# A change to a kernel

A Trainium2 kernel in raw Bass. Each change is traced through the code before it is run; then its result is given, and at the end why.

## The inputs

From the reference program:

~~~python
kernel_name = 'mk_early_fusion_d1_tok_img768_r4_8e5db4'
~~~

The reference program's inputs, by name, type and shape:

~~~text
x: float32 [2, 3, 64, 64]
txt: float32 [2, 32, 192]
L0_tok_W0: float32 [64, 48]
L0_tok_b0: float32 [64]
L0_tok_W1: float32 [64, 192]
L0_tok_b1: float32 [64]
L0_tok_W2: float32 [64, 768]
L0_tok_b2: float32 [64]
L0_tok_Wf: float32 [192, 192]
L0_tok_bf: float32 [192]
L0_tok_idx0: int32 [4096]
L0_tok_idx1: int32 [1024]
L0_tok_idx2: int32 [256]
L0_attn_qkv_w: float32 [192, 576]
L0_attn_qkv_b: float32 [576]
L0_attn_proj_w: float32 [192, 192]
L0_attn_proj_b: float32 [192]
L0_attn_fc1_w: float32 [192, 768]
L0_attn_fc1_b: float32 [768]
L0_attn_fc2_w: float32 [768, 192]
L0_attn_fc2_b: float32 [192]
L0_attn_ln1_w: float32 [192]
L0_attn_ln1_b: float32 [192]
L0_attn_ln2_w: float32 [192]
L0_attn_ln2_b: float32 [192]
L0_ffn_gate_w: float32 [32, 192]
L0_ffn_W1: float32 [32, 192, 512]
L0_ffn_b1: float32 [32, 512]
L0_ffn_W2: float32 [32, 512, 512]
L0_ffn_b2: float32 [32, 512]
L0_ffn_W3: float32 [32, 512, 64]
L0_ffn_b3: float32 [32, 64]
L0_ffn_Wl: float32 [32, 64, 192]
L0_ffn_bl: float32 [32, 192]
~~~

## The kernel

This version passes the check below. Parts that the changes do not touch are left out, as marked.

~~~python
from contextlib import ExitStack
import concourse.bass as bass
from concourse import mybir
ALU = mybir.AluOpType
ACT = mybir.ActivationFunctionType
AX_X = mybir.AxisListType.X
F32 = mybir.dt.float32
BF16 = mybir.dt.bfloat16
I32 = mybir.dt.int32
U32 = mybir.dt.uint32
NBATCH, CH, IMG = 2, 3, 64
TXT = 32
EMB = 64
D = 192
NIMG = IMG * IMG // 16
NTOK = NIMG + TXT
HEAD = 16
HID = 768
E = 32
EHID, BOT = 512, 64
LEVELS = ((1, 5, 6), (2, 3, 24), (4, 1, 96))
TC = 96
NC = NBATCH * NTOK // TC
CPB = NTOK // TC
NT = NBATCH * NTOK
DH = D // 2
SLOTS = 128
MAXB = 2 * NT // SLOTS + E
SHARED = 11520
WBUF = 4
NUMBER, ACTIVE, SPENT, EXPERT, SLOT = range(5)
NQ = 42
GROUPS = [(4 * g, min(4, NQ - 4 * g)) for g in range(11)]
PAIRS = [(2 * i, 0 if i < 16 else 1 if i < 20 else 2) for i in range(21)]
def dram_views(a):
    x = a["x"]
    v = {}
    v["x0"] = x.rearrange("b c y (h w) -> (y h) (b c) w", h=2)
    v["x1"] = x.rearrange("b c (p i) (h w) -> h p (b c) i w", i=2, h=4)
    v["x2"] = x.rearrange("b c (p i) (h w) -> h p (b c) i w", i=4, h=8)
    v["i0"] = a["L0_tok_idx0"].rearrange("(t p g) -> p t g", t=2, p=128)
    v["i1"] = a["L0_tok_idx1"].rearrange("(p k) -> p k", k=8)
    v["i2"] = a["L0_tok_idx2"].rearrange("(p k) -> p k", k=2)
    return v
def column(ap):
    return ap.rearrange("(n o) -> n o", o=1)
def row(ap):
    return ap.rearrange("(o n) -> o n", o=1)
def fusion_kernel(nc, a, out):
    rows = nc.dram_tensor("expert_rows", [(MAXB + 3) * SLOTS, D], F32, kind="Internal").ap()
    dv = dram_views(a)
    out_chunks = out.rearrange("b (c p) d -> (b c) p d", p=TC)
    with ExitStack() as ctx:
        def sb(name, shape, dt=F32):
            return ctx.enter_context(nc.sbuf_tensor(name, shape, dt))
        def sem(name):
            return ctx.enter_context(nc.semaphore(name))
# ... lines 58 to 60 left out
            def carve(name, shape):
                n = 1
                for k in shape[1:]:
                    n *= k
                at[0] += n
                assert at[0] <= SHARED, name
                v = shared[0:shape[0], at[0] - n:at[0]]
                if len(shape) == 3:
                    return v.rearrange("p (a b) -> p a b", b=shape[2])
                return v.rearrange("p (a b c) -> p a b c", b=shape[2], c=shape[3]) if len(shape) == 4 else v
# ... lines 71 to 73 left out
        bank = [ctx.enter_context(nc.psum_tensor(f"bank{i}", [128, 512], F32)) for i in range(8)]
# ... lines 75 to 79 left out
        minus_half = sb("minus_half", [128, NC])
        hat1 = early("hat1", [128, NBATCH, NIMG]); hat2 = sb("hat2", [32, NBATCH, NIMG])
        hat_t = early("hat_t", [128, NBATCH, NIMG])
        off1 = sb("off1", [128, NBATCH]); off2 = sb("off2", [32, NBATCH])
        x0 = early("x0", [128, 6, 32]); x1 = early("x1", [128, 6, 2, 16]); x2 = early("x2", [128, 6, 4, 8])
        x1r = early("x1r", [128, 24, 8]); x2r = early("x2r", [128, 96, 2])
        idx = sb("idx", [128, NQ], I32); hi_i = sb("hi_i", [128, NQ], I32); lo_i = sb("lo_i", [128, NQ], I32)
        hi_bf = sb("hi_bf", [128, NQ], BF16); lo_f = sb("lo_f", [128, NQ])
# ... lines 88 to 97 left out
        tb = sb("tb", [EMB, 3]); bf_bc = sb("bf_bc", [TC, D])
        f0T = early("f0T", [48, 512]); f12T = early("f12T", [96, 4, 128])
        y0T = early("y0T", [EMB, 512]); y1T = sb("y1T", [EMB, 128]); y2T = sb("y2T", [EMB, 32])
        g1 = sb("g1", [128, D]); g2 = sb("g2", [32, D])
        h3 = late("h3", [TC, NC, D]); x2t = late("x2t", [TC, NC, D]); xT = late("xT", [DH + 1, 2, NT])
        h1T = late("h1T", [128, 6, NT])
        h = sb("h", [TC, NC, D]); an = sb("an", [TC, NC, D]); norm = sb("norm", [TC, NC, D])
        stats = sb("stats", [TC, NC, 6]); mv = sb("mv", [TC, NC, 2])
        var_e = sb("var_e", [TC, NC]); r1 = sb("r1", [TC, NC]); r2 = sb("r2", [TC, NC]); r12 = sb("r12", [TC, NC])
        rt = sb("rt", [TC, NC])
        qT = attn("qT", [DH, 2, NT]); oT = attn("oT", [DH + 1, 2, NT])
        qe = attn("qe", [DH, 2, NTOK]); ke = attn("ke", [TC, 2, D])
        kt = attn("kt", [TC, NC, D]); vt = attn("vt", [TC, NC, 2, DH + 1])
        kv = attn("kv", [DH, 4, DH]); ks = attn("ks", [DH, 4, DH]); ksum = sb("ksum", [DH, 4])
        den = attn("den", [DH, 2, NTOK])
        qkv_w = sb("qkv_w", [DH + 1, 2, 3 * D]); proj_w = sb("proj_w", [DH + 1, 2, D])
        fc1_w = sb("fc1_w", [DH, 2, HID]); fc2_w = sb("fc2_w", [128, 6, D])
        fc1_b = sb("fc1_b", [128, 6]); fc2_bc = sb("fc2_bc", [TC, D])
        lnw = sb("lnw", [DH, 4, 2])
        sc = routing("sc", [TC, NC, E]); sm = sb("sm", [TC, NC]); top = sb("top", [TC, NC, 8])
        topi = sb("topi", [TC, NC, 8], U32); topf = sb("topf", [TC, NC, 2]); tw = sb("tw", [TC, NC, 2])
        tws = sb("tws", [TC, NC]); oneh = routing("oneh", [TC, 2, NC, E]); sel = routing("sel", [TC, NC, E])
        cnt = routing("cnt", [TC, NC, E]); pre = routing("pre", [TC, NC + 1, E]); rank = routing("rank", [TC, NC, E])
        place = routing("place", [TC, NC, E]); placed = routing("placed", [TC, NC, E])
        dest_f = sb("dest_f", [TC, NC, 2]); dest = sb("dest", [TC, NC, 2], I32)
        blk_i = sb("blk_i", [TC, E], I32); blk = sb("blk", [TC, 2, E])
        cum = sb("cum", [TC, 2, 2, E]); before = sb("before", [TC, 2, E]); due = sb("due", [TC, E])
        part = sb("part", [128, 1]); facts = sb("facts", [TC, 4, E]); fact = sb("fact", [TC, 4])
        table = sb("table", [1, 5, TC], I32); total = sb("total", [1, 2], I32); total_f = sb("total_f", [1, 2])
        ew1 = sb("ew1", [DH + 1, WBUF, 2, EHID]); ew2 = sb("ew2", [128, WBUF, 4, EHID]); ew3 = sb("ew3", [128, WBUF, 4 * BOT])
        ewl = sb("ewl", [BOT + 1, WBUF, D]); eb2 = sb("eb2", [128, WBUF, EHID])
        zero = sb("zero", [SLOTS, D])
        bx = sb("bx", [SLOTS, D]); bxT = sb("bxT", [DH + 1, 2, SLOTS]); bh1 = sb("bh1", [SLOTS, EHID]); bh1T = sb("bh1T", [128, 4, SLOTS])
        bpre = sb("bpre", [SLOTS, EHID]); bh2 = sb("bh2", [SLOTS, EHID]); bh2T = sb("bh2T", [128, 4, SLOTS])
        bw3 = sb("bw3", [128, 4 * BOT]); bzT = sb("bzT", [BOT + 1, SLOTS]); by = sb("by", [SLOTS, D])
        base = an
        picked_y = h1T[0:TC, :, 0:2 * D].rearrange("p c (k d) -> p c k d", k=2)
        s_x = sem("x_loaded"); s_x12 = sem("x12_loaded"); s_idx = sem("idx_loaded")
        s_tw = sem("token_weights_loaded"); s_aw = sem("attn_weights_loaded"); s_txt = sem("text_loaded")
        s_id = sem("identity_built"); s_cst = sem("constants_built"); s_off = sem("hat_offsets_built")
        s_wT = sem("weights_turned"); s_wTc = sem("turned_weights_copied")
        s_hi = sem("hi_ready"); s_bc = sem("hi_spread"); s_hot = sem("hi_onehot_ready"); s_gat = sem("pair_gathered")
        s_pick = sem("pair_picked"); s_xr = sem("x_reordered"); s_hatp = sem("hat_position"); s_hat = sem("hats_built")
        s_fT = sem("features_turned"); s_fTc = sem("features_copied"); s_y = sem("levels_done"); s_yc = sem("levels_copied")
        s_g = sem("level_fused"); s_gc = sem("level_fused_copied"); s_h = sem("h_summed"); s_hc = sem("h_ready")
        s_st = sem("stats_ready"); s_r = sem("rstd_ready"); s_n = sem("normed"); s_nT = sem("normed_turned")
        s_xT = sem("xT_ready"); s_q = sem("q_done"); s_qe = sem("q_exp"); s_qc = sem("q_ready")
        s_kv = sem("kv_done"); s_ke = sem("k_exp"); s_vc = sem("v_ready"); s_kc = sem("k_ready")
        s_kvs = sem("kv_summed"); s_kvc = sem("kv_ready"); s_o = sem("attn_out"); s_oc = sem("attn_out_ready")
        s_pr = sem("proj_done"); s_x2 = sem("x2_ready"); s_base = sem("base_ready")
        s_f1 = sem("fc1_done"); s_f1c = sem("fc1_ready"); s_f2 = sem("fc2_done"); s_h3 = sem("h3_ready")
        s_lg = sem("logits_done"); s_mx = sem("logits_shifted"); s_ex = sem("exp_done"); s_sel = sem("selected")
        s_rk = sem("ranks_done"); s_sched = sem("schedule_ready"); s_bzo = sem("ones_row_set")
        s_dest = sem("row_numbers_ready"); s_fact = sem("facts_ready"); s_tab = sem("tables_spread")
        s_sc = sem("tokens_scattered"); s_xl = sem("block_loaded"); s_xt = sem("block_turned"); s_xc = sem("block_x_ready")
        s_kl = sem("expert_loaded"); s_w1 = sem("block_w1_done"); s_h1 = [sem(f"block_h1_half_{g}") for g in range(2)]
        s_t1 = sem("block_h1_turned"); s_h1T = [sem(f"block_h1T_half_{g}") for g in range(2)]
# ... lines 155 to 161 left out
        s_dc = sem("vector_chain"); s_pc = sem("pool_chain"); s_ac = sem("scalar_chain"); s_ones = sem("ones_rows")
        block = ctx.enter_context(nc.Block())
        def lookup(eng, t, at, lo, hi):
            return eng.value_load(table[0:1, t, bass.ds(at, 1)], min_val=lo, max_val=hi)
        def blocks(eng):
            return eng.value_load(total[0:1, 0:1], min_val=2, max_val=MAXB)
        def chained(eng, s):
            count = [0]
            def link(ins):
                count[0] += 1
                ins.then_inc(s, 1)
                eng.wait_ge(s, count[0])
            return link
        def load_expert(sp, k, s):
            e = lookup(sp, ACTIVE, k, 0, E - 1)
            def at(name):
                return a[name][bass.ds(e, 1)]
            sp.dma_start(ew1[0:DH, s, :, :], at("L0_ffn_W1").rearrange("o (k p) h -> p (o k) h", p=DH)).then_inc(s_ew[s], 16)
            sp.dma_start(ew1[DH:DH + 1, s, 1, :], at("L0_ffn_b1")).then_inc(s_ew[s], 16)
            sp.dma_start(ew2[:, s, :, :], at("L0_ffn_W2").rearrange("o (k p) h -> p (o k) h", p=128)).then_inc(s_ew[s], 16)
            sp.dma_start(eb2[:, s, :], at("L0_ffn_b2").to_broadcast([128, EHID])).then_inc(s_ew[s], 16)
            sp.dma_start(ew3[:, s, :].rearrange("p (k h) -> p k h", k=4),
                         at("L0_ffn_W3").rearrange("o (k p) h -> p (o k) h", p=128)).then_inc(s_ew[s], 16)
            sp.dma_start(ewl[0:BOT, s, :], at("L0_ffn_Wl").rearrange("o p h -> (o p) h")).then_inc(s_ew[s], 16)
            sp.dma_start(ewl[BOT:BOT + 1, s, :], at("L0_ffn_bl")).then_inc(s_ew[s], 16)
        @block.sync
        def _(sp):
            sp.dma_start(idx[:, 0:32].rearrange("p (t g) -> p t g", t=2), dv["i0"]).then_inc(s_idx, 16)
            sp.dma_start(idx[:, 32:40], dv["i1"]).then_inc(s_idx, 16)
            sp.dma_start(idx[:, 40:42], dv["i2"]).then_inc(s_idx, 16)
            sp.dma_start(x0[:, :, :], dv["x0"]).then_inc(s_x, 16)
            for i in range(4):
                for bc in range(6):
                    sp.dma_start(x1[i:128:4, bc, :, :], dv["x1"][i, :, bc]).then_inc(s_x12, 16)
            for i in range(8):
                for bc in range(6):
                    sp.dma_start(x2[i:128:8, bc, :, :], dv["x2"][i, :, bc]).then_inc(s_x12, 16)
            sp.wait_ge(s_zero, 1)
            sp.dma_start(rows.rearrange("(k p) d -> p k d", p=SLOTS),
                         zero[:, :].unsqueeze(1).to_broadcast([SLOTS, MAXB + 3, D])).then_inc(s_zd, 16)
            sp.wait_ge(s_sched, 1)
            rounds = sp.value_load(total[0:1, 1:2], min_val=1, max_val=E // WBUF)
            def tell_loaded(s, loads):
                sp.wait_ge(s_ew[s], loads)
                sp.nop(nofuse=True).then_inc(s_kl, 1)
            with sp.Fori(0, rounds) as i:
                for j in range(WBUF):
                    k = sp.snap(i * WBUF + j)
                    sp.wait_ge(s_wl, lookup(sp, SPENT, k, 1, MAXB + 1))
                    sp.nop(nofuse=True)
                    load_expert(sp, k, (j + 1) % WBUF)
                    if j:
                        tell_loaded(j, i * 112 + 112)
                tell_loaded(0, i * 112 + 112)
            for c in range(NC):
                sp.wait_ge(s_fin, c + 1)
                sp.dma_start(out_chunks[c], an[:, c, :]).then_inc(s_out, 16)
            sp.wait_ge(s_out, 16 * NC)
        @block.gpsimd
        def _(pool):
            link = chained(pool, s_pc)
            link(pool.memset(ident[:, :], 0.0))
            link(pool.affine_select(out=ident[:, :], in_=ident[:, :], compare_op=ALU.not_equal, fill=1.0, base=0,
                                    pattern=[[-1, 128]], channel_multiplier=1))
            pool.tensor_copy(ident_bf[:, :], ident[:, :]).then_inc(s_id, 1)
            pool.iota(neg_part[:, :], [[0, 1]], base=0, channel_multiplier=-1,
                      allow_small_or_imprecise_dtypes=True).then_inc(s_id, 1)
            pool.iota(iota_slot[:, :], [[1, E]], base=0, channel_multiplier=0,
                      allow_small_or_imprecise_dtypes=True).then_inc(s_id, 1)
            pool.iota(hat_t[:, :, :], [[0, NBATCH], [1, NIMG]], base=0, channel_multiplier=0,
                      allow_small_or_imprecise_dtypes=True).then_inc(s_off, 1)
            pool.iota(off1[:, :], [[64, NBATCH]], base=0, channel_multiplier=-1,
                      allow_small_or_imprecise_dtypes=True).then_inc(s_off, 1)
            pool.iota(off2[:, :], [[16, NBATCH]], base=0, channel_multiplier=-1,
                      allow_small_or_imprecise_dtypes=True).then_inc(s_off, 1)
            pool.memset(ones[:, :], 1.0).then_inc(s_cst, 1)
# ... lines 238 to 252 left out
            for i in range(3):
                pool.dma_start(tb[:, i:i + 1], column(a[f"L0_tok_b{i}"])).then_inc(s_tw, 16)
            pool.dma_start(bf_bc[:, :], row(a["L0_tok_bf"]).to_broadcast([TC, D])).then_inc(s_tw, 16)
            for b in range(NBATCH):
                pool.dma_start(h[TC - TXT:TC, CPB * b + CPB - 1, :], a["txt"][b]).then_inc(s_txt, 16)
            pool.dma_start(qkv_w[0:DH, :, :], a["L0_attn_qkv_w"].rearrange("(k p) n -> p k n", p=DH)).then_inc(s_aw, 16)
# ... lines 259 to 266 left out
            for k in range(6):
                pool.dma_start(fc1_b[:, k:k + 1], column(a["L0_attn_fc1_b"][k * 128:(k + 1) * 128])).then_inc(s_aw, 16)
            pool.dma_start(fc2_bc[:, :], row(a["L0_attn_fc2_b"]).to_broadcast([TC, D])).then_inc(s_aw, 16)
            pool.wait_ge(s_st, 1)
            link(pool.tensor_scalar(var_e[:, :], mv[:, :, 1], 1e-5, None, ALU.add))
            link(pool.tensor_tensor(r1[:, :], var_e[:, :], minus_half[0:TC, :], ALU.pow))
            link(pool.tensor_tensor(rt[:, :], r1[:, :], r1[:, :], ALU.mult))
            link(pool.tensor_tensor(rt[:, :], rt[:, :], mv[:, :, 1], ALU.mult))
            link(pool.tensor_scalar(rt[:, :], rt[:, :], 1e-8, None, ALU.add))
            link(pool.tensor_tensor(r2[:, :], rt[:, :], minus_half[0:TC, :], ALU.pow))
            pool.tensor_tensor(r12[:, :], r1[:, :], r2[:, :], ALU.mult).then_inc(s_r, 1)
            pool.wait_ge(s_r, 1)
            for t in (oT, xT):
# ... lines 280 to 283 left out
            pool.wait_ge(s_st, 2)
            link(pool.tensor_scalar(var_e[:, :], mv[:, :, 1], 1e-8, None, ALU.add))
            pool.tensor_tensor(r1[:, :], var_e[:, :], minus_half[0:TC, :], ALU.pow).then_inc(s_r, 1)
            pool.wait_ge(s_aw, 16 * 21)
            for c in range(NC):
                link(pool.tensor_tensor(base[:, c, :], h[:, c, :], x2t[:, c, :], ALU.add))
                pool.tensor_tensor(base[:, c, :], base[:, c, :], fc2_bc[:, :], ALU.add).then_inc(s_base, 1)
            pool.wait_ge(s_st, 3)
            link(pool.tensor_scalar(var_e[:, :], mv[:, :, 1], 1e-5, None, ALU.add))
            pool.tensor_tensor(r1[:, :], var_e[:, :], minus_half[0:TC, :], ALU.pow).then_inc(s_r, 1)
            pool.wait_ge(s_dest, 1)
            pool.wait_ge(s_zd, 16)
            for c in range(NC):
                for k in range(2):
                    pool.indirect_dma_start(out=rows[:, :], out_offset=bass.IndirectOffsetOnAxis(ap=dest[:, c, k:k + 1], axis=0),
                                            in_=norm[:, c, :], in_offset=None).then_inc(s_sc, 16)
            pool.wait_ge(s_sc, 16 * 2 * NC)
            def load_block(b1):
                pool.dma_start(bx[:, :], rows[bass.ds(b1 * SLOTS, SLOTS), :]).then_inc(s_xl, 16)
            def store_block(b1):
                pool.wait_ge(s_by, b1 + 1)
                pool.nop(nofuse=True)
                pool.dma_start(rows[bass.ds(b1 * SLOTS, SLOTS), :], by[:, :]).then_inc(s_ys, 16)
                pool.wait_ge(s_ys, b1 * 16)
                pool.nop(nofuse=True).then_inc(s_yfree, 1)
            pool.nop(nofuse=True).then_inc(s_yfree, 1)
            nb = blocks(pool)
            load_block(1)
            for b1 in (1, 2):
                pool.wait_ge(s_xt, b1)
                load_block(b1 + 1)
            with pool.Fori(1, nb) as b1:
                pool.wait_ge(s_xt, b1 + 2)
                pool.nop(nofuse=True)
                load_block(b1 + 3)
                store_block(b1)
            store_block(nb)
            for c in range(NC):
                for k in range(2):
                    pool.indirect_dma_start(out=picked_y[:, c, k, :], out_offset=None, in_=rows[:, :],
                                            in_offset=bass.IndirectOffsetOnAxis(ap=dest[:, c, k:k + 1], axis=0)
                                            ).then_inc(s_pk, 16)
        @block.vector
        def _(dve):
            link = chained(dve, s_dc)
            dve.memset(zero[:, :], 0.0).then_inc(s_zero, 1)
            dve.wait_ge(s_idx, 48)
            for (at, n), bits in zip(((0, 32), (32, 8), (40, 2)), (5, 3, 1)):
                dve.tensor_scalar(hi_i[:, at:at + n], idx[:, at:at + n], bits, None, ALU.logical_shift_right)
                last = dve.tensor_scalar(lo_i[:, at:at + n], idx[:, at:at + n], (1 << bits) - 1, None, ALU.bitwise_and)
            link(last)
            dve.tensor_copy(hi_bf[:, :], hi_i[:, :]).then_inc(s_hi, 1)
            link(dve.tensor_copy(lo_f[:, :], lo_i[:, :]))
            dve.wait_ge(s_id, 3)
            for l, (at, n) in enumerate(((0, 32), (32, 8), (40, 2))):
                w = 1 << LEVELS[l][1]
                last = dve.tensor_tensor(lo_mask[l][:, :, :], iota_lo[:, 0:w].unsqueeze(1).to_broadcast([128, n, w]),
                                         lo_f[:, at:at + n].unsqueeze(2).to_broadcast([128, n, w]), ALU.is_equal)
            link(last)
            dve.tensor_scalar(part[:, :], neg_part[:, :], -1.0, None, ALU.mult)
            dve.wait_ge(s_off, 3)
            for l, (t, n) in enumerate(((hat1, 64), (hat2, 16))):
                p = t.shape[0]
                link(dve.tensor_scalar(t[:, :, :], hat_t[0:p, :, :], n / NIMG, 0.5 * n / NIMG - 0.5, ALU.mult, ALU.add))
                dve.tensor_scalar(t[:, :, :], t[:, :, :], 0.0, float(n - 1), ALU.max, ALU.min).then_inc(s_hatp, 1)
            for i, (q, l) in enumerate(PAIRS):
                f, w = LEVELS[l][2], 1 << LEVELS[l][1]
# ... lines 351 to 353 left out
                link(dve.tensor_tensor(tmp, bank[6 + i % 2][:, 0:384].rearrange("p (k f w) -> p k f w", k=2, w=w),
                                       lo_mask[l][:, q0:q0 + 2, :].unsqueeze(2).to_broadcast([128, 2, f, w]), ALU.mult))
                dst = feat[l][:, :, :].rearrange("p b (k f) -> p k b f", f=f // 2)[:, q0:q0 + 2]
                src = picked[:, i % 2, :].rearrange("p (k b f w) -> p k b f w", k=2, b=2, w=w)
                dve.tensor_reduce(dst, src, AX_X, ALU.add).then_inc(s_pick, 1)
            dve.wait_ge(s_fT, 2)
            dve.tensor_copy(f12T[:, :, :], bank[1][0:96, :].rearrange("p (a q) -> p a q", a=4)).then_inc(s_fTc, 1)
# ... lines 361 to 375 left out
            def normalise(dst, src, scale, c):
                return dve.tensor_scalar(dst[:, c, :], src[:, c, :], mv[:, c, 0:1], scale[:, c:c + 1],
                                         ALU.subtract, ALU.mult)
            def turned(first, k_lnw):
                for k in range(2):
                    for b in range(NBATCH):
                        i = 2 * k + b
                        dve.wait_ge(s_nT, first + i + 1)
                        dst = xT[0:DH, k, b * NTOK:(b + 1) * NTOK]
                        if k_lnw is None:
                            ins = dve.tensor_copy(dst, bank[i][0:DH, 0:NTOK])
                        else:
                            ins = dve.tensor_scalar(dst, bank[i][0:DH, 0:NTOK], lnw[:, k_lnw, k:k + 1],
                                                    lnw[:, k_lnw + 1, k:k + 1], ALU.mult, ALU.add)
                        ins.then_inc(s_xT, 1)
            dve.wait_ge(s_r, 1)
# ... lines 392 to 411 left out
            kvp = bank[2][0:DH, 0:4 * (DH + 1)].rearrange("p (g n) -> p g n", g=4)
            dve.tensor_tensor(kv[:, :, :], kvp[:, :, 0:DH], heads[:, :].unsqueeze(1).to_broadcast([DH, 4, DH]), ALU.mult).then_inc(s_kvc, 1)
            link(dve.tensor_copy(ksum[:, :], kvp[:, :, DH]))
            dve.tensor_tensor(ks[:, :, :], heads[:, :].unsqueeze(1).to_broadcast([DH, 4, DH]),
                              ksum[:, :].unsqueeze(2).to_broadcast([DH, 4, DH]), ALU.mult).then_inc(s_kvc, 1)
            for i in range(4):
                b, m = i // 2, i % 2
                dve.wait_ge(s_o, i + 1)
                link(dve.reciprocal(den[:, i % 2, :], bank[6 + i % 2][0:DH, 0:NTOK]))
                dve.tensor_tensor(oT[0:DH, m, b * NTOK:(b + 1) * NTOK], bank[4 + i % 2][0:DH, 0:NTOK], den[:, i % 2, :],
                                  ALU.mult).then_inc(s_oc, 1)
            for c in range(NC):
                dve.wait_ge(s_pr, c + 1)
# ... lines 425 to 448 left out
            lg = bank[4][0:TC, 0:NC * E].rearrange("p (c e) -> p c e", c=NC)
            link(dve.tensor_reduce(sm[:, :], lg, AX_X, ALU.max))
            dve.tensor_tensor(sc[:, :, :], lg, sm[:, :].unsqueeze(2).to_broadcast([TC, NC, E]), ALU.subtract).then_inc(s_mx, 1)
            dve.wait_ge(s_ex, 1)
            link(dve.tensor_reduce(sm[:, :], sc[:, :, :], AX_X, ALU.add))
            link(dve.reciprocal(sm[:, :], sm[:, :]))
            link(dve.tensor_tensor(sc[:, :, :], sc[:, :, :], sm[:, :].unsqueeze(2).to_broadcast([TC, NC, E]), ALU.mult))
            for c in range(NC):
                last = dve.max(top[:, c, :], sc[:, c, :])
# ... lines 458 to 462 left out
            for k in range(2):
                last = dve.tensor_tensor(oneh[:, k, :, :], iota_slot[0:TC, 0:E].unsqueeze(1).to_broadcast([TC, NC, E]),
                                         topf[:, :, k:k + 1].to_broadcast([TC, NC, E]), ALU.is_equal)
            link(last)
            ins = dve.tensor_tensor(sel[:, :, :], oneh[:, 0, :, :], oneh[:, 1, :, :], ALU.add)
            ins.then_inc(s_sel, 1)
            link(dve.tensor_tensor(tws[:, :], top[:, :, 0], top[:, :, 1], ALU.add))
            link(dve.tensor_scalar(tws[:, :], tws[:, :], 1e-20, None, ALU.add))
            link(dve.reciprocal(tws[:, :], tws[:, :]))
            link(dve.tensor_tensor(tw[:, :, :], top[:, :, 0:2], tws[:, :].unsqueeze(2).to_broadcast([TC, NC, 2]), ALU.mult))
            dve.wait_ge(s_rk, 1)
            link(dve.tensor_copy(cnt[:, :, :], bank[5][0:TC, 0:NC * E].rearrange("p (c e) -> p c e", c=NC)))
            link(dve.memset(pre[:, 0, :], 0.0))
            for c in range(NC):
                link(dve.tensor_tensor(pre[:, c + 1, :], pre[:, c, :], cnt[:, c, :], ALU.add))
            link(dve.tensor_tensor(rank[:, :, :], bank[5][0:TC, NC * E:2 * NC * E].rearrange("p (c e) -> p c e", c=NC),
                                   pre[:, 0:NC, :], ALU.add))
            link(dve.tensor_scalar(due[:, :], pre[:, NC, :], float(SLOTS - 1), None, ALU.add))
            link(dve.tensor_copy(blk_i[:, :], due[:, :]))
            link(dve.tensor_scalar(blk_i[:, :], blk_i[:, :], SLOTS.bit_length() - 1, None, ALU.logical_shift_right))
            dve.tensor_scalar(blk[:, 1, :], pre[:, NC, :], 0.0, None, ALU.is_gt)
            link(dve.tensor_copy(blk[:, 0, :], blk_i[:, :]))
            link(dve.tensor_copy(cum[:, 0, :, :], blk[:, :, :]))
            at, step = 0, 1
            while step < E:
                dve.tensor_copy(cum[:, 1 - at, :, 0:step], cum[:, at, :, 0:step])
                link(dve.tensor_tensor(cum[:, 1 - at, :, step:E], cum[:, at, :, step:E], cum[:, at, :, 0:E - step], ALU.add))
                at, step = 1 - at, 2 * step
            upto = cum[:, at, :, :]
            link(dve.tensor_tensor(before[:, :, :], upto, blk[:, :, :], ALU.subtract))
            link(dve.tensor_scalar(due[:, :], before[:, 1, :], float(WBUF), None, ALU.add))
            for t, (limit, count) in enumerate(((before[:, 0, :], blk[:, 1, :]), (upto[:, 1, :], ones[0:TC, 0:E]),
                                                (due[:, :], blk[:, 0, :]), (before[:, 0, :], ones[0:TC, 0:E]))):
                last = dve.scalar_tensor_tensor(out=facts[:, t, :], in0=limit, scalar=part[0:TC, 0:1], in1=count,
                                                op0=ALU.is_le, op1=ALU.mult)
            link(last)
            link(dve.tensor_reduce(fact[:, :], facts[:, :, :], AX_X, ALU.add))
            dve.tensor_scalar(fact[:, ACTIVE:ACTIVE + 1], fact[:, ACTIVE:ACTIVE + 1], float(E - 1), None, ALU.min)
            link(dve.tensor_scalar(fact[:, SPENT:SPENT + 1], fact[:, SPENT:SPENT + 1], 1.0, None, ALU.add))
            dve.nop(nofuse=True).then_inc(s_fact, 1)
            link(dve.tensor_copy(total_f[0:1, :], upto[0:1, :, E - 1]))
            link(dve.tensor_copy(total[0:1, :], total_f[0:1, :]))
            link(dve.tensor_scalar(total_f[0:1, 1:2], total_f[0:1, 1:2], float(WBUF - 1), None, ALU.add))
            link(dve.tensor_copy(total[0:1, 1:2], total_f[0:1, 1:2]))
            link(dve.tensor_scalar(total[0:1, 1:2], total[0:1, 1:2], WBUF.bit_length() - 1, None, ALU.logical_shift_right))
            dve.wait_ge(s_tab, 1)
            link(dve.tensor_copy(table[0:1, 0:4, :], bank[6][0:1, 0:4 * TC].rearrange("p (t n) -> p t n", t=4)))
            link(dve.tensor_scalar(table[0:1, SLOT, :], table[0:1, NUMBER, :], WBUF - 1, None, ALU.bitwise_and))
            dve.nop(nofuse=True).then_inc(s_sched, 1)
            link(dve.tensor_scalar(before[:, 0, :], before[:, 0, :], 1.0, float(SLOTS), ALU.add, ALU.mult))
            link(dve.tensor_tensor(place[:, :, :], rank[:, :, :], before[:, 0, :].unsqueeze(1).to_broadcast([TC, NC, E]), ALU.add))
            for k in range(2):
                link(dve.tensor_tensor(placed[:, :, :], place[:, :, :], oneh[:, k, :, :], ALU.mult))
                link(dve.tensor_reduce(dest_f[:, :, k], placed[:, :, :], AX_X, ALU.add))
            link(dve.tensor_copy(dest[:, :, :], dest_f[:, :, :]))
            dve.nop(nofuse=True).then_inc(s_dest, 1)
            def copy_turned(dst, src, done):
                for g in range(2):
                    dve.tensor_copy(dst[:, 2 * g:2 * g + 2, :],
                                    src[:, g * 2 * SLOTS:(g + 1) * 2 * SLOTS].rearrange("p (k s) -> p k s", k=2)).then_inc(done[g], 1)
            def copy_h1(b1):
                dve.wait_ge(s_t1, b1)
                dve.nop(nofuse=True)
                copy_turned(bh1T, bank[2], s_h1T)
            def second_layers(b1, at):
                dve.wait_ge(s_w2, b1)
                slot = lookup(dve, SLOT, at, 0, WBUF - 1)
                dve.nop(nofuse=True)
                for g in range(2):
                    f = slice(g * EHID // 2, (g + 1) * EHID // 2)
                    dve.tensor_tensor(bpre[:, f], bank[1][:, f], eb2[:, bass.ds(slot, 1), f].rearrange("p o f -> p (o f)"),
                                      ALU.add).then_inc(s_pre[g], 1)
                dve.wait_ge(s_t2, b1)
                dve.nop(nofuse=True)
                copy_turned(bh2T, bank[3], s_h2T)
                e1 = lookup(dve, EXPERT, at, 1, E)
                dve.wait_ge(s_w3, b1)
                dve.nop(nofuse=True)
                dve.tensor_scalar(bzT[0:BOT, :], bank[5][0:BOT, 0:SLOTS], b3T[:, bass.ds(e1, 1)], None, ALU.add).then_inc(s_z, 1)
            nb = blocks(dve)
            copy_h1(1)
            with dve.Fori(0, nb - 1) as b:
                b1 = dve.snap(b + 1)
                second_layers(b1, b)
                copy_h1(b1 + 1)
            second_layers(nb, nb - 1)
            dve.wait_ge(s_pk, 16 * 2 * NC)
            for c in range(NC):
                link(dve.scalar_tensor_tensor(out=norm[:, c, :], in0=picked_y[:, c, 0, :], scalar=tw[:, c, 0:1],
                                              in1=h3[:, c, :], op0=ALU.mult, op1=ALU.add))
                dve.scalar_tensor_tensor(out=an[:, c, :], in0=picked_y[:, c, 1, :], scalar=tw[:, c, 1:2],
                                         in1=norm[:, c, :], op0=ALU.mult, op1=ALU.add).then_inc(s_fin, 1)
        @block.scalar
        def _(act):
            link = chained(act, s_ac)
            act.wait_ge(s_x12, 16 * 72)
            for b in range(NBATCH):
                for iy in range(2):
                    o = b * 12 + iy * 6
                    act.copy(x1r[:, o:o + 6, :].rearrange("p (x c) l -> p c x l", c=3),
                             x1[:, 3 * b:3 * b + 3, iy, :].rearrange("p c (l x) -> p c x l", x=2)).then_inc(s_xr, 1)
                for iy in range(4):
                    o = b * 48 + iy * 12
                    act.copy(x2r[:, o:o + 12, :].rearrange("p (x c) l -> p c x l", c=3),
                             x2[:, 3 * b:3 * b + 3, iy, :].rearrange("p c (l x) -> p c x l", x=4)).then_inc(s_xr, 1)
            act.wait_ge(s_id, 3)
            for g, (q, n) in enumerate(GROUPS):
                act.wait_ge(s_bc, g + 1)
                if g >= 2:
                    act.wait_ge(s_gat, 2 * (g - 1))
                link(act.activation(hot_t[:, g % 2, 0:n * 128], bank[4 + g % 2][:, 0:n * 128], ACT.Abs, bias=neg_part[:, 0:1]))
                act.activation(hot[:, g % 2, 0:n * 128], hot_t[:, g % 2, 0:n * 128], ACT.Relu, scale=-1.0, bias=1.0).then_inc(s_hot, 1)
            act.wait_ge(s_hatp, 2)
            for t, o in ((hat1, off1), (hat2, off2)):
                for b in range(NBATCH):
                    link(act.activation(t[:, b, :], t[:, b, :], ACT.Abs, bias=o[:, b:b + 1]))
            for t in (hat1, hat2):
                act.activation(t[:, :, :], t[:, :, :], ACT.Relu, scale=-1.0, bias=1.0).then_inc(s_hat, 1)
            act.wait_ge(s_wT, 1)
            act.copy(w2T[:, :, :], bank[0][0:96, :].rearrange("p (g e) -> p g e", g=8)).then_inc(s_wTc, 1)
            act.wait_ge(s_wT, 2)
            act.copy(w0T[:, :], bank[1][0:48, 0:64]).then_inc(s_wTc, 1)
            act.copy(w1T[:, :, :], bank[1][0:96, 64:192].rearrange("p (g e) -> p g e", g=2)).then_inc(s_wTc, 1)
            act.copy(wfT[:, 2, :], bank[1][0:EMB, 192:384]).then_inc(s_wTc, 1)
            act.wait_ge(s_wT, 3)
            act.copy(wfT[:, 0:2, :], bank[2][0:EMB, 0:384].rearrange("p (l d) -> p l d", l=2)).then_inc(s_wTc, 1)
            act.wait_ge(s_wT, 4)
            act.copy(gateT[:, :, :], bank[3][0:DH, 0:64].rearrange("p (k e) -> p k e", k=2)).then_inc(s_wTc, 1)
            act.copy(b3T[:, 1:E + 1], bank[3][0:BOT, 320:352]).then_inc(s_wTc, 1)
            act.wait_ge(s_fT, 1)
            act.copy(f0T[:, :], bank[0][0:48, :]).then_inc(s_fTc, 1)
            act.wait_ge(s_y, 1)
            act.wait_ge(s_tw, 16 * 10)
            act.activation(y0T[:, :], bank[2][0:EMB, :], ACT.Identity, bias=tb[:, 0:1]).then_inc(s_yc, 1)
            act.wait_ge(s_g, 1)
            act.copy(g1[:, :], bank[4][:, 0:D]).then_inc(s_gc, 1)
            act.wait_ge(s_g, 2)
            act.copy(g2[:, :], bank[5][0:32, 0:D]).then_inc(s_gc, 1)
            for i in range(4):
                act.wait_ge(s_q, i + 1)
# ... lines 603 to 605 left out
            for c in range(NC):
# ... lines 607 to 609 left out
                act.activation(ke[:, c % 2, :], bank[c % 2][0:TC, 0:D], ACT.Exp).then_inc(s_vc, 1)
                act.copy(vt[:, c, :, 0:DH], bank[c % 2][0:TC, D:2 * D].rearrange("p (m e) -> p m e", m=2)).then_inc(s_ke, 1)
            for i in range(12):
                f, b = i // 2, i % 2
# ... lines 614 to 617 left out
            act.activation(sc[:, :, :], sc[:, :, :], ACT.Exp).then_inc(s_ex, 1)
            act.wait_ge(s_sched, 1)
            def copy_x(b1):
                act.wait_ge(s_xt, b1)
                act.nop(nofuse=True)
                act.copy(bxT[0:DH, :, :], bank[4][0:DH, 0:2 * SLOTS].rearrange("p (k s) -> p k s", k=2)).then_inc(s_xc, 1)
            def gelu_1(b1):
                act.wait_ge(s_w1, b1)
                act.nop(nofuse=True)
                for g in range(2):
                    f = slice(g * EHID // 2, (g + 1) * EHID // 2)
                    act.activation(bh1[:, f], bank[0][:, f], ACT.Gelu).then_inc(s_h1[g], 1)
            def gelu_2(b1):
                for g in range(2):
                    f = slice(g * EHID // 2, (g + 1) * EHID // 2)
                    act.wait_ge(s_pre[g], b1)
                    act.nop(nofuse=True)
                    act.activation(bh2[:, f], bpre[:, f], ACT.Gelu).then_inc(s_h2[g], 1)
            def fetch_w3(at):
                slot = lookup(act, SLOT, at, 0, WBUF - 1)
                act.copy(bw3[:, :], ew3[:, bass.ds(slot, 1), :].rearrange("p o f -> p (o f)")).then_inc(s_w3c, 1)
            def copy_y(b1):
                act.wait_ge(s_wl, b1 + 1)
                act.nop(nofuse=True)
                act.wait_ge(s_yfree, b1)
                act.nop(nofuse=True)
                act.copy(by[:, :], bank[6][0:SLOTS, 0:D]).then_inc(s_by, 1)
            act.nop(nofuse=True).then_inc(s_by, 1)
            nb = blocks(act)
# ... lines 647 to 659 left out
        def _(pe):
            pe.wait_ge(s_hi, 1)
            pe.wait_ge(s_id, 3)
            def spread(g):
                q, n = GROUPS[g]
                if g >= 2:
                    pe.wait_ge(s_hot, g - 1)
                for k in range(n):
                    ins = pe.matmul(bank[4 + g % 2][:, k * 128:(k + 1) * 128], hi_bf[:, q + k:q + k + 1].to_broadcast([128, 128]),
                                    ident_bf[:, :], start=True, stop=True)
                ins.then_inc(s_bc, 1)
            def gather(g):
# ... lines 672 to 675 left out
                if g == 8:
                    pe.wait_ge(s_xr, 12)
                for k in range(0, n, 2):
                    i = (q + k) // 2
                    l = PAIRS[i][1]
                    rows = (x0, x1r, x2r)[l][:, :, :].rearrange("p f w -> p (f w)")
                    if i >= 2:
                        pe.wait_ge(s_pick, i - 1)
# ... lines 684 to 713 left out
            pe.wait_ge(s_pick, 16)
            for b in range(NBATCH):
                for t in range(2):
                    ins = pe.transpose(bank[0][0:48, (b * 2 + t) * 128:(b * 2 + t + 1) * 128],
                                       feat[0][:, b, t * 48:(t + 1) * 48], ident[:, :])
            ins.then_inc(s_fT, 1)
            pe.wait_ge(s_pick, 21)
            for b in range(NBATCH):
                pe.transpose(bank[1][0:96, b * 128:(b + 1) * 128], feat[1][:, b, :], ident[:, :])
            for b in range(NBATCH):
                ins = pe.transpose(bank[1][0:96, 256 + b * 128:256 + (b + 1) * 128], feat[2][:, b, :], ident[:, :])
            ins.then_inc(s_fT, 1)
# ... lines 726 to 748 left out
            def turn_normed(first):
                pe.wait_ge(s_n, first + NC)
                for k in range(2):
                    for b in range(NBATCH):
                        for t in range(CPB):
                            ins = pe.transpose(bank[2 * k + b][0:DH, t * TC:(t + 1) * TC],
                                               norm[:, b * CPB + t, k * DH:(k + 1) * DH], ident[0:TC, 0:TC])
                        ins.then_inc(s_nT, 1)
# ... lines 757 to 776 left out
            pe.wait_ge(s_kc, NC)
            for b in range(NBATCH):
                for m in range(2):
                    for t in range(CPB):
# ... lines 781 to 834 left out
            ins.then_inc(s_tab, 1)
            pe.wait_ge(s_sched, 1)
            def turn_block(b1):
                pe.wait_ge(s_xl, b1 * 16)
                pe.nop(nofuse=True)
                for k in range(2):
                    ins = pe.transpose(bank[4][0:DH, k * SLOTS:(k + 1) * SLOTS], bx[:, k * DH:(k + 1) * DH], ident[:, :])
                ins.then_inc(s_xt, 1)
            def w1_block(b1, at):
                pe.wait_ge(s_xc, b1)
                pe.nop(nofuse=True)
                slot = lookup(pe, SLOT, at, 0, WBUF - 1)
                pe.wait_ge(s_kl, lookup(pe, NUMBER, at, 1, E))
                pe.nop(nofuse=True)
                for k in range(2):
                    r = DH + k
                    ins = pe.matmul(bank[0][:, :], bxT[0:r, k, :], ew1[0:r, bass.ds(slot, 1), k, :].rearrange("p o f -> p (o f)"),
                                    start=(k == 0), stop=(k == 1))
                ins.then_inc(s_w1, 1)
            def turn_hidden(b1, hidden, ready, to, done):
                for k in range(4):
                    if k % 2 == 0:
                        pe.wait_ge(ready[k // 2], b1)
                        pe.nop(nofuse=True)
                    ins = pe.transpose(to[:, k * SLOTS:(k + 1) * SLOTS], hidden[:, k * 128:(k + 1) * 128], ident[:, :])
                ins.then_inc(done, 1)
            def w2_block(b1, at):
                slot = lookup(pe, SLOT, at, 0, WBUF - 1)
                for k in range(4):
                    if k % 2 == 0:
                        pe.wait_ge(s_h1T[k // 2], b1)
                        pe.nop(nofuse=True)
                    ins = pe.matmul(bank[1][:, :], bh1T[:, k, :], ew2[:, bass.ds(slot, 1), k, :].rearrange("p o f -> p (o f)"),
                                    start=(k == 0), stop=(k == 3))
                ins.then_inc(s_w2, 1)
                return slot
            def w3_block(b1):
                pe.wait_ge(s_w3c, b1)
                pe.nop(nofuse=True)
                for k in range(4):
                    if k % 2 == 0:
                        pe.wait_ge(s_h2T[k // 2], b1)
                        pe.nop(nofuse=True)
                    ins = pe.matmul(bank[5][0:BOT, 0:SLOTS], bw3[:, k * BOT:(k + 1) * BOT], bh2T[:, k, :], start=(k == 0), stop=(k == 3))
                ins.then_inc(s_w3, 1)
            def wl_block(b1, slot):
                pe.wait_ge(s_z, b1)
                pe.nop(nofuse=True)
                pe.wait_ge(s_by, b1)
                pe.nop(nofuse=True)
                pe.matmul(bank[6][:, 0:D], bzT[:, :], ewl[:, bass.ds(slot, 1), :].rearrange("p o f -> p (o f)"),
                          start=True, stop=True).then_inc(s_wl, 1)
# ... lines 887 to 904 left out
_INS = (["x", "txt"] + [f"L0_tok_{n}" for n in ("W0", "b0", "W1", "b1", "W2", "b2", "Wf", "bf", "idx0", "idx1", "idx2")]
# ... lines 906 to 908 left out
def kernel(**inputs):
# ... lines 910 to 915 left out
    for name in _INS:
        a = _np.ascontiguousarray(inputs[name])
        arrays[f"in_{name}_dram"] = a
        args[name] = nc.dram_tensor(f"in_{name}_dram", a.shape, _mybir.dt.from_np(a.dtype), kind="ExternalInput").ap()
    out = nc.dram_tensor("out_0_dram", (NBATCH, NTOK, D), F32, kind="ExternalOutput").ap()
# ... lines 921 to 924 left out
~~~

## The check

Each version is built for the chip and then run in the instruction-level simulator with its race detector on. The run must end, and the outputs must be finite and agree with the reference within bounds. A version can fail by a data race, a semaphore race, a deadlock, NaN or inf, wrong values, a read of memory that it has not written, or a refusal by the build. The simulator fills memory that was never written with NaN and refuses most reads of bytes that still belong to an earlier tile.

## Change 1, to the kernel above

~~~diff
--- before.py
+++ after.py
@@ -121,7 +121,7 @@
         place = routing("place", [TC, NC, E]); placed = routing("placed", [TC, NC, E])
         dest_f = sb("dest_f", [TC, NC, 2]); dest = sb("dest", [TC, NC, 2], I32)
         blk_i = sb("blk_i", [TC, E], I32); blk = sb("blk", [TC, 2, E])
-        cum = sb("cum", [TC, 2, 2, E]); before = sb("before", [TC, 2, E]); due = sb("due", [TC, E])
+        cum = sb("cum", [TC, 2, 2, E]); before = sb("before", [TC, 2, E]); due = sb("due", [TC, E]); row_0 = sb("row_0", [TC, E])
         part = sb("part", [128, 1]); facts = sb("facts", [TC, 4, E]); fact = sb("fact", [TC, 4])
         table = sb("table", [1, 5, TC], I32); total = sb("total", [1, 2], I32); total_f = sb("total_f", [1, 2])
         ew1 = sb("ew1", [DH + 1, WBUF, 2, EHID]); ew2 = sb("ew2", [128, WBUF, 4, EHID]); ew3 = sb("ew3", [128, WBUF, 4 * BOT])
@@ -191,11 +191,11 @@
             sp.dma_start(idx[:, 40:42], dv["i2"]).then_inc(s_idx, 16)
             sp.dma_start(x0[:, :, :], dv["x0"]).then_inc(s_x, 16)
             for i in range(4):
-                for bc in range(6):
-                    sp.dma_start(x1[i:128:4, bc, :, :], dv["x1"][i, :, bc]).then_inc(s_x12, 16)
+                for iy in range(2):
+                    sp.dma_start(x1[i:128:4, :, iy, :], dv["x1"][i, :, :, iy]).then_inc(s_x12, 16)
             for i in range(8):
-                for bc in range(6):
-                    sp.dma_start(x2[i:128:8, bc, :, :], dv["x2"][i, :, bc]).then_inc(s_x12, 16)
+                for iy in range(4):
+                    sp.dma_start(x2[i:128:8, :, iy, :], dv["x2"][i, :, :, iy]).then_inc(s_x12, 16)
             sp.wait_ge(s_zero, 1)
             sp.dma_start(rows.rearrange("(k p) d -> p k d", p=SLOTS),
                          zero[:, :].unsqueeze(1).to_broadcast([SLOTS, MAXB + 3, D])).then_inc(s_zd, 16)
@@ -206,6 +206,8 @@
                 sp.nop(nofuse=True).then_inc(s_kl, 1)
             with sp.Fori(0, rounds) as i:
                 for j in range(WBUF):
+                    if j:
+                        sp.wait_ge(s_xl, 16)
                     k = sp.snap(i * WBUF + j)
                     sp.wait_ge(s_wl, lookup(sp, SPENT, k, 1, MAXB + 1))
                     sp.nop(nofuse=True)
@@ -307,6 +309,7 @@
                 pool.wait_ge(s_ys, b1 * 16)
                 pool.nop(nofuse=True).then_inc(s_yfree, 1)
             pool.nop(nofuse=True).then_inc(s_yfree, 1)
+            pool.wait_ge(s_sched, 1)
             nb = blocks(pool)
             load_block(1)
             for b1 in (1, 2):
@@ -490,6 +493,13 @@
                 at, step = 1 - at, 2 * step
             upto = cum[:, at, :, :]
             link(dve.tensor_tensor(before[:, :, :], upto, blk[:, :, :], ALU.subtract))
+            link(dve.tensor_scalar(row_0[:, :], before[:, 0, :], 1.0, float(SLOTS), ALU.add, ALU.mult))
+            link(dve.tensor_tensor(place[:, :, :], rank[:, :, :], row_0[:, :].unsqueeze(1).to_broadcast([TC, NC, E]), ALU.add))
+            for k in range(2):
+                link(dve.tensor_tensor(placed[:, :, :], place[:, :, :], oneh[:, k, :, :], ALU.mult))
+                link(dve.tensor_reduce(dest_f[:, :, k], placed[:, :, :], AX_X, ALU.add))
+            link(dve.tensor_copy(dest[:, :, :], dest_f[:, :, :]))
+            dve.nop(nofuse=True).then_inc(s_dest, 1)
             link(dve.tensor_scalar(due[:, :], before[:, 1, :], float(WBUF), None, ALU.add))
             for t, (limit, count) in enumerate(((before[:, 0, :], blk[:, 1, :]), (upto[:, 1, :], ones[0:TC, 0:E]),
                                                 (due[:, :], blk[:, 0, :]), (before[:, 0, :], ones[0:TC, 0:E]))):
@@ -509,13 +519,6 @@
             link(dve.tensor_copy(table[0:1, 0:4, :], bank[6][0:1, 0:4 * TC].rearrange("p (t n) -> p t n", t=4)))
             link(dve.tensor_scalar(table[0:1, SLOT, :], table[0:1, NUMBER, :], WBUF - 1, None, ALU.bitwise_and))
             dve.nop(nofuse=True).then_inc(s_sched, 1)
-            link(dve.tensor_scalar(before[:, 0, :], before[:, 0, :], 1.0, float(SLOTS), ALU.add, ALU.mult))
-            link(dve.tensor_tensor(place[:, :, :], rank[:, :, :], before[:, 0, :].unsqueeze(1).to_broadcast([TC, NC, E]), ALU.add))
-            for k in range(2):
-                link(dve.tensor_tensor(placed[:, :, :], place[:, :, :], oneh[:, k, :, :], ALU.mult))
-                link(dve.tensor_reduce(dest_f[:, :, k], placed[:, :, :], AX_X, ALU.add))
-            link(dve.tensor_copy(dest[:, :, :], dest_f[:, :, :]))
-            dve.nop(nofuse=True).then_inc(s_dest, 1)
             def copy_turned(dst, src, done):
                 for g in range(2):
                     dve.tensor_copy(dst[:, 2 * g:2 * g + 2, :],
@@ -555,18 +558,21 @@
         @block.scalar
         def _(act):
             link = chained(act, s_ac)
-            act.wait_ge(s_x12, 16 * 72)
-            for b in range(NBATCH):
-                for iy in range(2):
-                    o = b * 12 + iy * 6
-                    act.copy(x1r[:, o:o + 6, :].rearrange("p (x c) l -> p c x l", c=3),
-                             x1[:, 3 * b:3 * b + 3, iy, :].rearrange("p c (l x) -> p c x l", x=2)).then_inc(s_xr, 1)
-                for iy in range(4):
-                    o = b * 48 + iy * 12
-                    act.copy(x2r[:, o:o + 12, :].rearrange("p (x c) l -> p c x l", c=3),
-                             x2[:, 3 * b:3 * b + 3, iy, :].rearrange("p c (l x) -> p c x l", x=4)).then_inc(s_xr, 1)
+            def reorder_x():
+                act.wait_ge(s_x12, 16 * 40)
+                for b in range(NBATCH):
+                    for iy in range(2):
+                        o = b * 12 + iy * 6
+                        act.copy(x1r[:, o:o + 6, :].rearrange("p (x c) l -> p c x l", c=3),
+                                 x1[:, 3 * b:3 * b + 3, iy, :].rearrange("p c (l x) -> p c x l", x=2)).then_inc(s_xr, 1)
+                    for iy in range(4):
+                        o = b * 48 + iy * 12
+                        act.copy(x2r[:, o:o + 12, :].rearrange("p (x c) l -> p c x l", c=3),
+                                 x2[:, 3 * b:3 * b + 3, iy, :].rearrange("p c (l x) -> p c x l", x=4)).then_inc(s_xr, 1)
             act.wait_ge(s_id, 3)
             for g, (q, n) in enumerate(GROUPS):
+                if g == 7:
+                    reorder_x()
                 act.wait_ge(s_bc, g + 1)
                 if g >= 2:
                     act.wait_ge(s_gat, 2 * (g - 1))
~~~

### Trace

1. The diff in order:
 - `row_0`, a new `[TC, E]` F32 tensor.
 - SP loads of `x1` and `x2` split by `iy` instead of `bc`, on `s_x12`.
 - SP expert loop: `sp.wait_ge(s_xl, 16)` when `j` is not 0.
 - Pool: `pool.wait_ge(s_sched, 1)` before `nb = blocks(pool)`.
 - DVE: the `place`/`placed`/`dest_f`/`dest` block and the `s_dest` nop move up, directly behind `before`, with `row_0` as scaled base.
 - DVE: the old block after `s_sched` goes.
 - ACT: the reorder copies become `reorder_x()`, called at `g == 7`, with `16 * 40` as wait.

2. `row_0` costs 32 × 4 = 128 bytes per partition. That growth is small, and the total cannot be formed because the carving is partly left out. Its only writer is the new `tensor_scalar(row_0[:, :], before[:, 0, :], 1.0, float(SLOTS), ALU.add, ALU.mult)`. It is linked, so `s_dc` is waited on before the add reads it. Both operands are SBUF F32, and `unsqueeze(1)` gives `[TC, 1, E]`, broadcast to `[TC, NC, E]`.

3. Shapes of the loads. The `x1` view is `h p (b c) i w` with i=2, h=4: `[4, 32, 6, 2, 16]`. `dv["x1"][i, :, :, iy]` is `[32, 6, 16]`. The destination `x1[i:128:4, :, iy, :]` has 128/4 = 32 partitions, 6 channels and 16 columns. For `x2` the view is `[8, 16, 6, 4, 8]`; the slice is `[16, 6, 8]`, and `x2[i:128:8, :, iy, :]` has 16 partitions, 6 and 8. The partition step is in dim 0 and the later dims stay inside the row, as the Trainium skill's DMA page requires. The last dim is contiguous on both sides.

4. Are all bytes still covered? In `x1`, i = 0..3 and iy = 0..1 reach each partition and each `iy` plane once; in `x2`, i = 0..7 and iy = 0..3 do so. The number of DMAs is 4·2 + 8·4 = 40, so the full count is 640. The wait is `16 * 40` = 640. Among these 40 loads in flight, none of which waits for another, the shared semaphore is safe only at its full total, and 640 is that total. This count closes the partial-landing question too.

5. Does the late reorder starve PE or let it read old bytes? `GROUPS[8]` starts at q = 32, pair i = 16, which `PAIRS` makes the first level-1 pair. Groups 0..7 cover i = 0..15, all level 0, and select `x0`. The first use of `x1r` is therefore gather(8), behind `pe.wait_ge(s_xr, 12)`. The reorder makes 2·(2 + 4) = 12 increments, so the number holds.

6. Could ACT and PE wait on each other? At g = 7 ACT waits only for `s_x12`, fed by SP DMAs that wait for nothing before them. It then issues 12 copies and proceeds to `s_bc` 8 and `s_gat` 12. PE needs `s_xr` 12 only in gather(8), while `hot` for g = 8 comes after the reorder in ACT's stream anyway. The inner lines of gather are left out, but no increment of `s_xr` depends on a PE step beyond those that let ACT leave g = 6: `s_bc` 7 and `s_gat` 10, that is gathers 0..4. Hence no cycle. The copies write `x1r` and `x2r`, which no `hot` activation touches.

7. The moved routing block: are its inputs ready? `rank` is linked after reading bank 5 and `pre`; `oneh` was linked before `sel`; `before` is linked immediately ahead. Each of the seven new instructions writing data is linked, including both `placed` products, so the second k does not overwrite `placed` before the first reduce has completed. The `s_dest` nop follows the wait on `dest`, so the sequencer instruction does not signal early.

8. Does the fact table now see a scaled `before`? The new line writes `row_0`, not `before[:, 0, :]`. The two facts that use `before[:, 0, :]` and the one that uses `before[:, 1, :]` see the unscaled values. `row_0` = (before + 1)·128, the same value that the removed code formed in place. `dest` is unchanged in value and is not written again.

9. `place` and `placed` lie in shared memory. Does an earlier write hit a live tensor? The time they move across contains the fact chain, the PE table product and the `table` copy. Those use `facts`, `fact`, `upto` (in `cum`), `total_f`, `total` and `table`, all plain `sb` tensors. `sel`, which PE read for the ranks, was finished at `s_rk`. Tensors needed at the end, such as `h3`, had to survive the same writes at the old place. No new overlap in time arises from the printed lines.

10. Pool starts the scatter earlier. It reads `dest` (step 7) and `norm`. The third normalisation of `norm` was consumed by PE before the logits that DVE reads, and DVE writes `norm` again only after `s_pk`. The zero fill of `rows` is waited on by `pool.wait_ge(s_zd, 16)`. The removed order also had given Pool `total`: previously `s_dest` came after `s_sched`. Now `total` may be unwritten at `s_dest`. The added `pool.wait_ge(s_sched, 1)` stands before `blocks(pool)`, and the nop that increments it comes after all linked `total` writes. That closes the read of unwritten bytes.

11. Can the new Pool wait hang? `s_sched` needs `s_tab`, which needs PE and `s_fact` from DVE. None of them needs `s_xl`, `s_sc` or another Pool action after `s_dest`. Pool's own preceding waits are `s_dest`, `s_zd` and `s_sc`, each fed without `s_sched`.

12. SP's new wait. In round 0, j = 0 waits on `s_wl` and loads the first active expert into slot 1. At j = 1 it waits for `s_xl` 16. Pool's `load_block(1)` needs only `s_sched` and the scatter, no expert, so it lands. SP then loads slot 2 and `tell_loaded(1, 112)` releases the first expert. At j = 2, j = 3, and in every later round up to the last, `s_xl` already stands at 16 or more and passes.

13. Which increment meets that 16? `load_block(2)` is issued only after `s_xt` 1, and PE reaches `s_xt` 1 only after `s_xl` 16. Only load 1 can meet the wait. The wait guards no data of SP; it only delays the loads.

14. The DVE link count: seven links removed and seven added, built outside the Fori loops, so `s_dc` values stay consistent. Other readers of `total` and `table` (SP, ACT, PE) still wait for `s_sched`; DVE follows its own links.

15. No fault was found. The riskiest new access is Pool's load of `total` after the earlier `s_dest`, closed by `pool.wait_ge(s_sched, 1)`; next is the gather of `x1r` at group 8, closed by `pe.wait_ge(s_xr, 12)`. What remains is the unseen carving and the hidden gather lines. The forecast is that the version passes.

Verdict before the run: it passes the check (chance of passing: 91 in 100).

### Result

The version passed the check.

## Why change 1 passed

A near version failed with a data race:

~~~text
RaceCondition: Single-core race (core 0)
READ(total) without proper synchronization with prior op WRITE(total) which is DVE instruction #251, but this READ is only synchronized with DVE instructions through #241.
Prior Instruction I-1124 : DVE TensorCopy wait:S[vector_chain]>=122 out=[dt.int32@total_set:[[2, 1], [1, 2]]] in=[dt.float32@total_f_set:[[2, 1], [1, 2]]]  update:S[vector_chain]++1
Current Instruction I-546 :  PL TensorLoad out=[R[Pool_tmp_load_total_545]] in=[dt.int32@total_set:[[2, 1], [1, 1]]] 
~~~

From that version to this one:

~~~diff
--- before.py
+++ after.py
@@ -310,4 +310,5 @@
                 pool.nop(nofuse=True).then_inc(s_yfree, 1)
             pool.nop(nofuse=True).then_inc(s_yfree, 1)
+            pool.wait_ge(s_sched, 1)
             nb = blocks(pool)
             load_block(1)
~~~

The easiest place to break was Pool's read of `total`. In the kernel before the change, DVE signalled `s_dest` after the `s_sched` nop. Pool's `pool.wait_ge(s_dest, 1)` therefore also ordered `nb = blocks(pool)` behind every write of `total`. The change moves the `dest` block and its nop ahead of the fact chain and ahead of `dve.tensor_copy(total[0:1, :], total_f[0:1, :])`, so `s_dest` no longer says anything about `total`. The added `pool.wait_ge(s_sched, 1)` restores the order: its nop follows the linked writes of `total`, and `blocks(pool)` follows the wait.

The near version lacks only that line. Its message names the pair: DVE TensorCopy I-1124 writing both elements of `total`, #251, and the Pool TensorLoad I-546, synchronised only through #241. That number is likely the linked copy into `dest`: without the nops, ten DVE instructions lead from it to the copy into `total`. The deciding rule, from the code and the message, is that a wait does not order what the signalling engine does after the increment.

Scaling into `row_0` also matters: the fact rows still read unscaled `before[:, 0, :]`. The full count 640 covers all 40 reordered loads.

The trace in hindsight. The forecast was right. Step 10 decided it: it saw that `s_dest` had formerly implied `total` and named the added wait. The recounts hold: 8 + 32 = 40 loads, 12 reorder copies, `s_gat` 12 at group 7, seven links moved. Step 10's claim about the third normalisation, step 11's path through PE to `s_tab` and step 6's gather order rest partly on left-out lines. The pass settles for the simulator that these orders hold and that the `s_xl` wait ends; a chip was not run.

To carry over. When a signal is moved earlier in a producer's stream, list everything its waiters read afterwards, not just the buffer the signal is named for, and check that each later-written item has its own wait.
